# A change to a kernel

A Trainium2 kernel in Tile for eight cores. Each change is traced through the code before it is run; then its result is given, and at the end why.

## The reference

~~~python
import numpy as np
import jax
import jax.numpy as jnp
def _softmax(x, axis=-1):
    return jax.nn.softmax(x, axis=axis)
def _gelu(x):
    return jax.nn.gelu(x, approximate=True)
def _silu(x):
    return jax.nn.silu(x)
def _sigmoid(x):
    return jax.nn.sigmoid(x)
def _layernorm(x, axis=-1, eps=1e-05):
    m = jnp.mean(x, axis=axis, keepdims=True)
    v = jnp.var(x, axis=axis, keepdims=True)
    return (x - m) / jnp.sqrt(v + eps)
def _scatter_add(tgt, idx, src, axis=0):
    return tgt.at[idx].add(src)
def _segment_sum(src, seg, n):
    return jax.ops.segment_sum(src, seg, n)
kernel_name = 'mk_adaln_d1_jaxref_r4_70e246'
def setup_float32(seed: int=0):
    np.random.seed(seed)
    _w = jnp.asarray
    def _L0_attn_setup():
        import jax, jax.numpy as jnp
        import numpy as np
        N_HEADS = 16
        D_MODEL = 256
        SEQ_LEN = 512
        BATCH = 4
        key = jax.random.key(0)
        k1, k2, k3 = jax.random.split(key, 3)
        std = 1.0 / np.sqrt(D_MODEL)
        x = jax.random.normal(k1, (BATCH, SEQ_LEN, D_MODEL), dtype=jnp.float32)
        w_qkv = std * jax.random.normal(k2, (D_MODEL, 3 * D_MODEL), dtype=jnp.float32)
        w_o = std * jax.random.normal(k3, (D_MODEL, D_MODEL), dtype=jnp.float32)
        return {'x': x, 'w_qkv': w_qkv, 'w_o': w_o}
    _L0_attn_in = _L0_attn_setup()
    def _L0_ffn_setup():
        import jax, jax.numpy as jnp
        import numpy as np
        N_EXPERTS = 8
        TOP_K = 2
        D_MODEL = 256
        HIDDEN = 1024
        ROUTED_H = 256
        BATCH, SEQ = (2, 1024)
        key = jax.random.key(0)
        ks = jax.random.split(key, 8)
        std = 0.02
        return {'x': jax.random.normal(ks[0], (BATCH, SEQ, D_MODEL), dtype=jnp.float32), 'w12': std * jax.random.normal(ks[1], (N_EXPERTS, 2 * ROUTED_H, D_MODEL), dtype=jnp.float32), 'w3': std * jax.random.normal(ks[2], (N_EXPERTS, D_MODEL, ROUTED_H), dtype=jnp.float32), 'shared_w1': std * jax.random.normal(ks[3], (HIDDEN, D_MODEL), dtype=jnp.float32), 'shared_w2': std * jax.random.normal(ks[4], (HIDDEN, D_MODEL), dtype=jnp.float32), 'shared_w3': std * jax.random.normal(ks[5], (D_MODEL, HIDDEN), dtype=jnp.float32), 'router_w': std * jax.random.normal(ks[6], (N_EXPERTS, D_MODEL), dtype=jnp.float32), 'expert_bias': jnp.zeros((N_EXPERTS,), dtype=jnp.float32)}
    _L0_ffn_in = _L0_ffn_setup()
    _L0_c = _w((lambda *s: np.random.randn(*s).astype(np.float32) * 0.05)(8, 256))
    _L0_wmod = _w((lambda *s: np.random.randn(*s).astype(np.float32) * 0.05)(256, 6 * 256) * 256 ** (-0.5))
    _d = {'L0_attn_x': _L0_attn_in['x'], 'L0_attn_w_qkv': _L0_attn_in['w_qkv'], 'L0_attn_w_o': _L0_attn_in['w_o'], 'L0_ffn_w12': _L0_ffn_in['w12'], 'L0_ffn_w3': _L0_ffn_in['w3'], 'L0_ffn_shared_w1': _L0_ffn_in['shared_w1'], 'L0_ffn_shared_w2': _L0_ffn_in['shared_w2'], 'L0_ffn_shared_w3': _L0_ffn_in['shared_w3'], 'L0_ffn_router_w': _L0_ffn_in['router_w'], 'L0_ffn_expert_bias': _L0_ffn_in['expert_bias'], 'L0_c': _L0_c, 'L0_wmod': _L0_wmod}
    _x0 = _d['L0_attn_x']
    _d['L0_attn_x'] = jax.random.normal(jax.random.fold_in(jax.random.key(0), 1), (8, 1024, 256), dtype=_x0.dtype)
    del _x0
    return _d
def reference_float32(L0_attn_x, L0_attn_w_qkv, L0_attn_w_o, L0_ffn_w12, L0_ffn_w3, L0_ffn_shared_w1, L0_ffn_shared_w2, L0_ffn_shared_w3, L0_ffn_router_w, L0_ffn_expert_bias, L0_c, L0_wmod):
    def _L0_attn_ref(x, w_qkv, w_o):
        import jax, jax.numpy as jnp
        import numpy as np
        N_HEADS = 16
        D_MODEL = 256
        SEQ_LEN = 512
        BATCH = 4
        *lead, seq_len, d_model = x.shape
        head_dim = d_model // N_HEADS
        qkv = x @ w_qkv
        qkv = qkv.reshape(*qkv.shape[:-1], N_HEADS, 3 * head_dim)
        qkv = jnp.einsum('...Thd->...hTd', qkv)
        q, k, v = jnp.split(qkv, 3, axis=-1)
        scores = jnp.einsum('...hqd,...hkd->...hqk', q, k) / np.sqrt(d_model).astype(x.dtype)
        causal = jnp.tri(seq_len, dtype=bool)
        scores = jnp.where(causal, scores, jnp.asarray(-1e+30, dtype=scores.dtype))
        attn = jax.nn.softmax(scores, axis=-1)
        out = jnp.einsum('...hqk,...hkd->...qhd', attn, v)
        out = out.reshape(*out.shape[:-2], d_model)
        return out @ w_o
    def _L0_ffn_ref(x, w12, w3, shared_w1, shared_w2, shared_w3, router_w, expert_bias):
        import jax, jax.numpy as jnp
        import numpy as np
        N_EXPERTS = 8
        TOP_K = 2
        D_MODEL = 256
        HIDDEN = 1024
        ROUTED_H = 256
        BATCH, SEQ = (2, 1024)
        b, s, d = x.shape
        xf = x.reshape(-1, d)
        shared = jax.nn.silu(xf @ shared_w1.T) * (xf @ shared_w2.T) @ shared_w3.T
        scores = jax.nn.sigmoid(xf @ router_w.T)
        _, top_idx = jax.lax.top_k(scores + expert_bias, TOP_K)
        mask = jax.nn.one_hot(top_idx, N_EXPERTS, dtype=xf.dtype).sum(axis=-2)
        gates = scores * mask
        h12 = jnp.einsum('td,ehd->teh', xf, w12)
        h1, h2 = jnp.split(h12, 2, axis=-1)
        h = jax.nn.silu(h1) * h2 * gates[:, :, None]
        routed = jnp.einsum('teh,edh->td', h, w3)
        return (shared + routed).reshape(b, s, d)
    x = L0_attn_x
    mod = (_silu(L0_c) @ L0_wmod).reshape(L0_c.shape[0], 6, 1, -1)
    sa, ca, ga, sb, cb, gb = (mod[:, 0], mod[:, 1], mod[:, 2], mod[:, 3], mod[:, 4], mod[:, 5])
    ga = (2 * (ga >= 0) - 1) * jnp.maximum(jnp.abs(ga), 0.25)
    gb = (2 * (gb >= 0) - 1) * jnp.maximum(jnp.abs(gb), 0.25)
    h = _layernorm(x, axis=-1) * (1 + ca) + sa
    x = x + ga * _L0_attn_ref(h, L0_attn_w_qkv, L0_attn_w_o)
    h = _layernorm(x, axis=-1) * (1 + cb) + sb
    x = x + gb * _L0_ffn_ref(h, L0_ffn_w12, L0_ffn_w3, L0_ffn_shared_w1, L0_ffn_shared_w2, L0_ffn_shared_w3, L0_ffn_router_w, L0_ffn_expert_bias)
    return x
_drawn_inputs = setup_float32
def setup_float32(seed=0):
    import zlib
    import numpy as np
    out = dict(_drawn_inputs(seed))
    spreads = {'L0_ffn_expert_bias': (0.0, 0.8)}
    factors = {'L0_ffn_w12': 8.0,
     'L0_ffn_w3': 8.0,
     'L0_ffn_shared_w1': 6.794,
     'L0_ffn_shared_w2': 6.728,
     'L0_ffn_shared_w3': 6.709,
     'L0_ffn_router_w': 8.0}
    for name, (base, spread) in spreads.items():
        noise = np.random.default_rng([zlib.crc32(name.encode()), seed]).standard_normal(out[name].shape)
        drawn = base * np.exp(spread * noise) if base else spread * noise
        out[name] = jnp.asarray(drawn.astype(out[name].dtype))
    for name, factor in factors.items():
        out[name] = (out[name] * factor).astype(out[name].dtype)
    return out
def setup_inputs():
    return {k: jnp.asarray(v).astype(jnp.bfloat16) for k, v in setup_float32(0).items()}
def reference(**inputs):
    out = reference_float32(**{k: v.astype(jnp.float32) for k, v in inputs.items()})
    return jax.tree.map(lambda v: v.astype(jnp.bfloat16), out)
~~~

## The kernel

This version passes the check below.

~~~python
from collections import deque
from concourse import mybir
import concourse.bass as bass
BF = mybir.dt.bfloat16
F32 = mybir.dt.float32
U32 = mybir.dt.uint32
ALU = mybir.AluOpType
AF = mybir.ActivationFunctionType
AX = mybir.AxisListType
CORES = ("core_a", "core_b", "hbm")
W = 2304
def input_shard_spec():
    return {
        "L0_attn_x": (CORES, None, None),
        "L0_c": (CORES, None),
        "L0_ffn_w12": (CORES, None, None),
        "L0_ffn_w3": (CORES, None, None),
        "L0_ffn_shared_w1": (CORES, None),
        "L0_ffn_shared_w2": (CORES, None),
        "L0_ffn_shared_w3": (None, CORES),
    }
def kernel(tc, ins, outs):
    nc = tc.nc
    out = outs[0]
    x_d = ins["L0_attn_x"]
    c_d = ins["L0_c"]
    wqkv_d, wo_d = ins["L0_attn_w_qkv"], ins["L0_attn_w_o"]
    w12_d, w3_d = ins["L0_ffn_w12"], ins["L0_ffn_w3"]
    s1_d, s2_d, s3_d = ins["L0_ffn_shared_w1"], ins["L0_ffn_shared_w2"], ins["L0_ffn_shared_w3"]
    rw_d, eb_d, wmod_d = ins["L0_ffn_router_w"], ins["L0_ffn_expert_bias"], ins["L0_wmod"]
    V, S, G, T = nc.vector, nc.scalar, nc.gpsimd, nc.tensor
    ALLC = [list(range(8))]
    with tc.sbuf_pool(name="const", bufs=1) as cp, tc.sbuf_pool(name="work", bufs=3) as wp, \
            tc.sbuf_pool(name="pt", bufs=6) as ptp, tc.sbuf_pool(name="hb", bufs=3) as hbp, \
            tc.tile_pool(name="dram", bufs=1, space=bass.MemoryType.DRAM) as dp, \
            tc.psum_pool(name="ps_sc", bufs=2) as ps_sc, tc.psum_pool(name="ps_o", bufs=1) as ps_o, \
            tc.psum_pool(name="ps_m", bufs=3) as ps_m, \
            tc.manual_schedule(engines={mybir.EngineType.PE, mybir.EngineType.Activation, mybir.EngineType.Pool, mybir.EngineType.DVE}):
        x_sb = cp.tile([128, 8, 256], BF, name="x_sb")
        xv = x_d[0, :, :].rearrange("(t p) d -> p t d", p=128)
        cT = cp.tile([128, 2], BF, name="cT")
        wmod = cp.tile([128, 2, 1536], BF, name="wmod")
        wmv = wmod_d[:, :].rearrange("(k p) n -> p k n", p=128)
        wqkv = cp.tile([128, 2, 16, 48], BF, name="wqkv")
        wn = cp.tile([128, 4, 256], BF, name="wn")
        wn3 = cp.tile([128, 2, 256], BF, name="wn3")
        ws1 = cp.tile([128, 256], BF, name="ws1")
        ws2 = cp.tile([128, 256], BF, name="ws2")
        ws3 = cp.tile([128, 2, 128], BF, name="ws3")
        rw = cp.tile([8, 256], BF, name="rw")
        eb = cp.tile([128, 8], BF, name="eb")
        wo = cp.tile([128, 2, 256], BF, name="wo")
        nc.sync.dma_start(out=x_sb[:, 0:2, :], in_=xv[:, 0:2, :])
        nc.scalar.dma_start(out=cT[:], in_=c_d[0, :].rearrange("(k p) -> p k", p=128))
        nc.sync.dma_start(out=x_sb[:, 2:8, :], in_=xv[:, 2:8, :])
        nc.scalar.dma_start(out=wmod[:, :, 0:512], in_=wmv[:, :, 0:512])
        nc.sync.dma_start(out=wqkv[:], in_=wqkv_d[:, :].rearrange("(k p) (h c) -> p k h c", p=128, h=16))
        nc.sync.dma_start(out=wn[:], in_=w12_d[0, :, :].rearrange("(a p) d -> p a d", p=128))
        nc.sync.dma_start(out=wn3[:], in_=w3_d[0, :, :].rearrange("(a p) d -> p a d", p=128))
        nc.sync.dma_start(out=ws1[:], in_=s1_d[:, :])
        nc.sync.dma_start(out=ws2[:], in_=s2_d[:, :])
        nc.sync.dma_start(out=ws3[:], in_=s3_d[:, :].rearrange("(a p) h -> p a h", p=128))
        nc.sync.dma_start(out=wmod[:, :, 512:1536], in_=wmv[:, :, 512:1536])
        nc.sync.dma_start(out=wo[:], in_=wo_d[:, :].rearrange("(k p) n -> p k n", p=128))
        nc.sync.dma_start(out=rw[:], in_=rw_d[:, :])
        nc.sync.dma_start(out=eb[:], in_=eb_d[:].partition_broadcast(128))
        warm = cp.tile([128, 512], BF, name="warm")
        V.memset(warm[:], 0.0)
        neghalf = cp.tile([128, 2], F32, name="neghalf")
        G.memset(neghalf[:], -0.5)
        ident = cp.tile([128, 128], BF, name="ident")
        G.affine_select(out=ident[:], in_=warm[:, 0:128], pattern=[[-1, 128]], base=0, channel_multiplier=1,
                        compare_op=ALU.not_equal, fill=1.0)
        tload = cp.tile([128, 1], F32, name="tload")
        S.activation(tload[:], warm[:, 0:1], AF.Exp)
        z = cp.tile([128, 8, 256], BF, name="z")
        hT = cp.tile([128, 2, 1024], BF, name="hT", tag="hT")
        wqp = cp.tile([128, 2, 16, 32], BF, name="wqp")
        wkp = cp.tile([128, 2, 16, 32], BF, name="wkp")
        VO = cp.tile([128, 8, 16, 17], BF, name="VO")
        QT = cp.tile([128, 4, 1024], BF, name="QT", tag="QT")
        KT = cp.tile([128, 4, 1024], BF, name="KT")
        AT = cp.tile([128, 2, 1024], BF, name="AT")
        x1 = cp.tile([128, 8, 256], F32, name="x1")
        h2T = cp.tile([128, 2, 1024], BF, name="h2T")
        modc = cp.tile([128, 8], F32, name="modc")
        gabs = cp.tile([128, 512], F32, name="gabs")
        gbc = cp.tile([128, 512], BF, name="gbc")
        wsh = cp.tile([128, W], BF, name="wsh")
        wall = cp.tile([128, 8, W], BF, name="wall")
        gB = [cp.tile([128, 8, 256], BF, name=f"gB{i}") for i in range(2)]
        g_d = dp.tile([4, 8, 256], BF, name="g_d")
        identf = cp.tile([128, 128], F32, name="identf")
        iota8 = cp.tile([128, 2, 8], F32, name="iota8")
        G.memset(wqp[:, :, :, 16:32], 0.0)
        G.memset(wkp[:, :, :, 16:32], 0.0)
        kb = cp.tile([128, 1], F32, name="kb")
        G.memset(kb[:], 0.0)
        for j in range(4):
            G.affine_select(out=kb[:], in_=kb[:], pattern=[[0, 1]], base=-32 * j - 16, channel_multiplier=1,
                            compare_op=ALU.not_equal, fill=1.0)
        sel = cp.tile([128, 4, 128], BF, name="sel")
        G.affine_select(out=sel[:], in_=warm[:].rearrange("p (g c) -> p g c", g=4), pattern=[[128, 4], [1, 128]],
                        base=-16, channel_multiplier=-32, compare_op=ALU.not_equal, fill=1.0)
        mT = cp.tile([128, 1024], BF, name="mT")
        G.memset(mT[:], 0.0)
        bones = cp.tile([128, 4], F32, name="bones")
        G.memset(bones[:], 1.0)
        G.affine_select(out=bones[:], in_=bones[:], pattern=[[-32, 4]], base=0, channel_multiplier=1, compare_op=ALU.is_ge, fill=0.0)
        G.affine_select(out=bones[:], in_=bones[:], pattern=[[32, 4]], base=31, channel_multiplier=-1, compare_op=ALU.is_ge, fill=0.0)
        G.tensor_copy(identf[:], ident[:])
        for e in range(8):
            G.memset(iota8[:, :, e:e + 1], float(e))
        pwm = ps_m.tile([128, 512], F32, name="pwm", tag="m")
        for _ in range(18):
            T.matmul(pwm[:], warm[:, 0:128], warm[:], start=True, stop=True)
        sF = cp.tile([128, 2], F32, name="sF")
        S.activation(sF[:], cT[:], AF.Exp, scale=-1.0)
        for k in range(2):
            S.copy(wqp[:, k, :, 0:16], wqkv[:, k, :, 0:16])
            S.copy(wkp[:, k, :, 0:16], wqkv[:, k, :, 16:32])
        V.tensor_scalar_add(sF[:], sF[:], 1.0)
        V.reciprocal(sF[:], sF[:])
        V.tensor_tensor(out=sF[:], in0=sF[:], in1=cT[:], op=ALU.mult)
        sT = cp.tile([128, 2, 2], BF, name="sT")
        V.tensor_copy(sT[:, 0, :], sF[:])
        V.tensor_tensor(out=sT[:, 1, :], in0=sF[:], in1=sT[:, 0, :], op=ALU.subtract)
        def mod_cols(cols, base):
            pm = ps_m.tile([128, 512], F32, name="pm", tag="m")
            for i, col in enumerate(cols):
                for k in range(2):
                    T.matmul(pm[:, i:i + 1], wmod[:, k, col:col + 128], sT[:, 0, k:k + 1], start=(k == 0), stop=(k == 1))
            V.tensor_copy(modc[:, base:base + 2], pm[:, 0:2])
            V.tensor_scalar_add(modc[:, base + 2:base + 4], pm[:, 2:4], 1.0)
        def ln_stats(src, tp):
            mv = wp.tile([128, 2, 2], F32, name="mv", bufs=4)
            for u in range(2):
                st = wp.tile([128, 6], F32, name="st")
                V.bn_stats(out=st[:], in_=src[:, 2 * tp + u, :])
                V.bn_aggr(out=mv[:, u, :], in_=st[:])
            rs = wp.tile([128, 2], F32, name="rs", bufs=4)
            G.tensor_scalar(out=rs[:], in0=mv[:, :, 1], scalar1=1e-5, scalar2=None, op0=ALU.add)
            G.tensor_tensor(out=rs[:], in0=rs[:], in1=neghalf[:], op=ALU.pow)
            return mv, rs
        lns = {}
        def ln1(tp):
            mv, rs = lns[tp]
            for u in range(2):
                t = 2 * tp + u
                V.tensor_scalar(out=z[:, t, :], in0=x_sb[:, t, :], scalar1=mv[:, u, 0:1], scalar2=rs[:, u:u + 1],
                                op0=ALU.subtract, op1=ALU.mult)
        def proj_t(zt, hdst):
            pt = ps_m.tile([128, 2, 256], BF, name="pt", tag="m")
            for u in range(2):
                for k in range(2):
                    T.transpose(pt[:, k, 128 * u:128 * u + 128], zt[:, u, 128 * k:128 * k + 128], ident[:])
            for k in range(2):
                V.tensor_scalar(out=hdst[:, k, :], in0=pt[:, k, :], scalar1=modc[:, 2 + k:3 + k],
                                scalar2=modc[:, k:k + 1], op0=ALU.mult, op1=ALU.add)
        def proj_qk(hsrc, g, mrows, qdst, kdst, k_act):
            pq = ps_m.tile([128, 2, 256], F32, name="pq", tag="m")
            if mrows is not None:
                T.matmul(pq[:].rearrange("p i q -> p (i q)"), warm[:, 0:128], warm[:], start=True, stop=True)
            for i, wsrc in enumerate((wqp, wkp)):
                for k in range(2):
                    T.matmul(pq[:, i, :], wsrc[:, k, 4 * g:4 * g + 4, :].rearrange("p h c -> p (h c)"),
                             hsrc[:, k, :], start=(k == 0), stop=(k == 1 and (i == 1 or mrows is None)))
                if i == 0 and mrows is not None:
                    T.matmul(pq[:, 0, :], sel[:, g, :], mrows, start=False, stop=True)
            V.tensor_copy(qdst, pq[:, 0, :])
            if k_act:
                S.activation(kdst, pq[:, 1, :], AF.Identity, bias=kb[:])
            else:
                V.tensor_scalar(out=kdst, in0=pq[:, 1, :], scalar1=kb[:], scalar2=None, op0=ALU.add)
        def proj_v(b):
            pv = ps_m.tile([128, 2, 16, 16], F32, name="pv", tag="m")
            if b:
                T.matmul(pv[:].rearrange("p u h c -> p (u h c)"), warm[:, 0:128], warm[:], start=True, stop=True)
            for u in range(2):
                t = 2 * b + u
                for k in range(2):
                    T.matmul(pv[:, u], hT[:, k, 128 * t:128 * t + 128], wqkv[:, k, :, 32:48],
                             start=(k == 0), stop=(k == 1))
            if b:
                V.tensor_copy(VO[:, 2 * b:2 * b + 2, :, 0:16].rearrange("p t h c -> p (t h) c"),
                              pv[:].rearrange("p t h c -> p (t h) c"))
            else:
                S.copy(VO[:, 2 * b:2 * b + 2, :, 0:16].rearrange("p t h c -> p (t h) c"),
                       pv[:].rearrange("p t h c -> p (t h) c"))
        def proj(b):
            ts = slice(256 * b, 256 * b + 256)
            proj_t(z[:, 2 * b:2 * b + 2, :], hT[:, :, ts])
            yield 270, 1000
            for g in range(4):
                proj_qk(hT[:, :, ts], g, mT[:, ts], QT[:, g, ts], KT[:, g, ts], False)
                yield 655, 0
            proj_v(b)
            yield 525, 0
        def gram():
            pgs = []
            for wsrc in (wqp, wkp):
                pg = ps_m.tile([128, 4, 128], F32, name="pgr", tag="m")
                for g in range(4):
                    for k in range(2):
                        w = wsrc[:, k, 4 * g:4 * g + 4, :].rearrange("p h c -> p (h c)")
                        T.matmul(pg[:, g, :], w, w, start=(k == 0), stop=(k == 1))
                pgs.append(pg)
            return pgs
        def bound(pgs):
            gq = x1[:, 0:2, :].rearrange("p a d -> p (a d)").rearrange("p (g c) -> p g c", g=4)
            V.tensor_tensor(out=gq.rearrange("p g (j c) -> p g j c", j=4), in0=pgs[0][:].rearrange("p g (j c) -> p g j c", j=4),
                            in1=bones[:, None, :, None].to_broadcast([128, 4, 4, 32]), op=ALU.mult)
            V.tensor_tensor(out=gq, in0=gq, in1=pgs[1][:], op=ALU.mult)
            yield
            rr = wp.tile([128, 4], F32, name="rr", bufs=1)
            V.tensor_reduce(out=rr[:], in_=gq, axis=AX.X, op=ALU.add)
            pm = ps_m.tile([128, 512], F32, name="pmx", tag="m")
            for c in range(4):
                T.matmul(pm[0:1, 128 * c:128 * c + 128], modc[:, c:c + 1], identf[:], start=True, stop=True)
            yield
            pn = ps_m.tile([128, 512], F32, name="pnx", tag="m")
            for g in range(4):
                T.matmul(pn[0:1, 4 * g:4 * g + 4], rr[:, g:g + 1], bones[:], start=True, stop=True)
            aa = wp.tile([1, 8], F32, name="aa", bufs=1)
            V.tensor_reduce(out=aa[:, 0:2], in_=pm[0:1, :].rearrange("p (i c) -> p i c", i=2), axis=AX.X, op=ALU.max,
                            apply_absolute_value=True)
            V.tensor_tensor(out=aa[:, 2:3], in0=aa[:, 0:1], in1=aa[:, 1:2], op=ALU.add)
            V.tensor_tensor(out=aa[:, 3:4], in0=aa[:, 2:3], in1=aa[:, 2:3], op=ALU.mult)
            V.tensor_reduce(out=aa[:, 4:5], in_=pn[0:1, 0:16], axis=AX.X, op=ALU.max)
            V.tensor_tensor(out=aa[:, 5:6], in0=aa[:, 3:4], in1=aa[:, 3:4], op=ALU.mult)
            fi = cp.tile([1, 1], mybir.dt.int32, name="fi")
            V.tensor_scalar(out=fi[:], in0=aa[:, 4:5], scalar1=aa[:, 5:6], scalar2=75.0 ** 2 / 256.0, op0=ALU.mult, op1=ALU.is_ge)
            flags.append(fi[0:1, 0:1])
        def row_max():
            flat = x1[:].rearrange("p t d -> p (t d)")
            msk, mrow = flat[:, 0:1920], flat[:, 1920:2048].rearrange("p (h t) -> p h t", t=8)
            nm = AT[:, 0, 0:128].rearrange("p (h t) -> p h t", t=8)
            zz, hh = h2T[:, 0, 0:512].rearrange("p (u d) -> p u d", u=2), h2T[:, 0, 512:1024].rearrange("p (k n) -> p k n", k=2)
            qs = h2T[:, 1, 0:512].rearrange("p (g q) -> p g q", g=4)
            G.memset(msk, 0.0)
            G.affine_select(out=msk, in_=msk, pattern=[[-1, 1920]], base=896, channel_multiplier=1, compare_op=ALU.is_ge, fill=-1e30)
            with tc.For_i(0, 4, 1) as b:
                xs = wp.tile([128, 2, 256], BF, name="xs", tag="at")
                V.tensor_copy(xs[:], x_sb[:, bass.ds(2 * b, 2), :])
                mv, rs = ln_stats(xs, 0)
                for u in range(2):
                    V.tensor_scalar(out=zz[:, u, :], in0=xs[:, u, :], scalar1=mv[:, u, 0:1], scalar2=rs[:, u:u + 1],
                                    op0=ALU.subtract, op1=ALU.mult)
                proj_t(zz, hh)
                for g in range(4):
                    proj_qk(hh, g, None, QT[:, g, bass.ds(256 * b, 256)], KT[:, g, bass.ds(256 * b, 256)], False)
            with tc.For_i(0, 8, 1) as t:
                V.tensor_copy(qs, QT[:, :, bass.ds(128 * t, 128)])
                for h in range(16):
                    g, j = h // 4, h % 4
                    sc = ps_sc.tile([128, 1024], F32, name="scm", tag="sc")
                    for k0 in range(0, 1024, 512):
                        T.matmul(sc[:, k0:k0 + 512], qs[32 * j:32 * j + 32, g, :],
                                 KT[32 * j:32 * j + 32, g, k0:k0 + 512], start=True, stop=True)
                    V.tensor_tensor(out=sc[:], in0=sc[:], in1=msk[:, bass.ds(896 - 128 * t, 1024)], op=ALU.add)
                    V.tensor_reduce(out=mrow[:, h, bass.ds(t, 1)], in_=sc[:], axis=AX.X, op=ALU.max)
            V.tensor_scalar_mul(nm, mrow, -1.0)
            for t in range(8):
                pmt = ps_m.tile([16, 128], BF, name="pmt", tag="m")
                T.transpose(pmt[:], nm[:, :, t], ident[:])
                V.tensor_copy(mT[0:16, 128 * t:128 * t + 128], pmt[:])
            for g in range(4):
                proj_qk(hT[:, :, 0:256], g, mT[:, 0:256], QT[:, g, 0:256], KT[:, g, 0:256], False)
        lns[0] = ln_stats(x_sb, 0)
        lns[1] = ln_stats(x_sb, 1)
        mod_cols([0, 128, 256, 384], 0)
        ln1(0)
        def weights():
            blocks = []
            for k in range(2):
                for a in range(4):
                    blocks.append((wn[:, a, 128 * k:128 * k + 128], 512 * k + 128 * a))
            for hc in range(2):
                for a in range(2):
                    blocks.append((wn3[:, a, 128 * hc:128 * hc + 128], 1024 + 256 * hc + 128 * a))
            for k in range(2):
                blocks.append((ws1[:, 128 * k:128 * k + 128], 1536 + 128 * k))
            for k in range(2):
                blocks.append((ws2[:, 128 * k:128 * k + 128], 1792 + 128 * k))
            for a in range(2):
                blocks.append((ws3[:, a, :], 2048 + 128 * a))
            for q in range(0, 18, 12):
                nb = min(12, 18 - q)
                pw = ps_sc.tile([128, 2048], BF, name="pwt", tag="sc")
                for i in range(nb):
                    T.transpose(pw[:, 128 * i:128 * i + 128], blocks[q + i][0], ident[:])
                c0 = blocks[q][1]
                S.copy(wsh[:, c0:c0 + 128 * nb], pw[:, 0:128 * nb])
                yield 330, 0
            with tc.collective(replica_groups=ALLC, shared_outs=[wall[:]], sems=1) as cc:
                cc.remote_dma_broadcast_einops(wall[:], wsh[:], remote_sem=cc.sems[0], repeat="R p f -> S p R f")
                cc.wait_inc(cc.sems[0], 16, acquire=[wall[:]])
        gb2 = cp.tile([128, 256], BF, name="gb2")
        rwT = cp.tile([128, 2, 8], F32, name="rwT")
        sB = cp.tile([128, 2, 2, 128], BF, name="sB")
        G.tensor_copy(sB[:].rearrange("p a k n -> p (a k) n"),
                      sT[:].rearrange("p a (k o) -> p (a k) o", o=1).to_broadcast([128, 4, 128]))
        def gating():
            mod_cols([768, 896, 1024, 1152], 4)
            yield 250, 0
            pg = ps_m.tile([128, 512], F32, name="pg", tag="m")
            for i, col in enumerate([512, 1280]):
                for q in range(4):
                    T.matmul(pg[:, 256 * i:256 * i + 256], sB[:, q // 2, q % 2, :], wmod[:, q % 2, col:col + 256],
                             start=(q == 0), stop=(q == 3))
            sg = x1[:, 6:8, :].rearrange("p a d -> p (a d)")
            V.tensor_scalar(out=sg, in0=pg[:], scalar1=0.0, scalar2=2.0, op0=ALU.is_ge, op1=ALU.mult)
            V.tensor_scalar_add(sg, sg, -1.0)
            S.activation(gabs[:], pg[:], AF.Abs)
            yield 1050, 700
            V.scalar_tensor_tensor(out=gbc[:], in0=gabs[:], scalar=0.25, in1=sg, op0=ALU.max, op1=ALU.mult)
            yield 0, 700
            V.tensor_tensor(out=wo[:], in0=wo[:], in1=gbc[:, None, 0:256].to_broadcast([128, 2, 256]), op=ALU.mult)
            V.tensor_scalar_mul(gb2[:], gbc[:, 256:512], 0.5)
            yield 0, 0
            pr = ps_m.tile([128, 2, 8], BF, name="pr", tag="m")
            for k in range(2):
                T.transpose(pr[:, k, :], rw[:, 128 * k:128 * k + 128], ident[0:8, 0:8])
            V.tensor_copy(rwT[:], pr[:])
            poolq.append(fold())
            yield 100, 0
        def fold():
            for r in range(0, 8, 2):
                V.tensor_tensor(out=wall[:, r:r + 2, 2048:2304], in0=wall[:, r:r + 2, 2048:2304],
                                in1=gb2[:, None, :].to_broadcast([128, 2, 256]), op=ALU.mult)
                yield
            for r in range(8):
                w3 = wall[:, r, 1024:1536].rearrange("p (i d) -> p i d", i=2)
                V.tensor_tensor(out=w3, in0=w3, in1=gb2[:, None, :].to_broadcast([128, 2, 256]), op=ALU.mult)
                yield
        steps = [(b, g, ktp) for b in range(4) for g in range(4) for ktp in range(b + 1)]
        tiles, po, ats = {}, {}, {}
        def qk(s, half=None):
            b, g, ktp = s
            diag = ktp == b
            halves = (0, 1) if half is None else (half,)
            scs = {a: ps_sc.tile([128, 2, 512], F32, name="sc", tag="sc") for a in halves}
            for kk in range(2):
                kt = 2 * ktp + kk
                q0 = 256 * b + (128 if diag and kk else 0)
                n = 256 * b + 256 - q0
                for a in halves:
                    for j in (2 * a, 2 * a + 1):
                        T.matmul(scs[a][:, j % 2, 256 * kk:256 * kk + n], KT[32 * j:32 * j + 32, g, 128 * kt:128 * kt + 128],
                                 QT[32 * j:32 * j + 32, g, q0:q0 + n], start=True, stop=True)
            ncol = 384 if diag else 512
            for a in halves:
                p = ptp.tile([128, 2, 512], BF, name="ptile", tag="pt")
                S.activation(p[:, :, 0:ncol], scs[a][:, :, 0:ncol], AF.Exp, scale=1.0 / 16.0)
                if diag:
                    pd = p[:].rearrange("p j (a c) -> p j a c", c=256)[:, :, :, 0:128]
                    G.affine_select(out=pd, in_=pd, pattern=[[0, 2], [0, 2], [1, 128]],
                                    base=0, channel_multiplier=-1, compare_op=ALU.is_ge, fill=0.0)
                tiles.setdefault(s, []).append(p)
        def pv(s):
            b, g, ktp = s
            diag = ktp == b
            first = ktp == 0
            if first:
                po[b, g] = ps_o.tile([128, 2, 4, 17], F32, name="po", tag="o")
                if b not in ats:
                    ats[b] = wp.tile([128, 2, 256], BF, name="at")
            o, ps = po[b, g], tiles.pop(s)
            for j in range(4):
                for kk in range(2):
                    kt = 2 * ktp + kk
                    for u in range(2):
                        if diag and kk and u == 0:
                            continue
                        c0 = 256 * kk + (128 * u if not (diag and kk) else 0)
                        T.matmul(o[:, u, j, :], ps[j // 2][:, j % 2, c0:c0 + 128], VO[:, kt, 4 * g + j, :],
                                 start=first, stop=(kt == 2 * b + u), skip_group_check=True)
                        first = False
            if diag:
                at = ats[b]
                rc = wp.tile([128, 2, 4], F32, name="rc")
                V.reciprocal(rc[:], o[:, :, :, 16])
                V.tensor_tensor(out=at[:, :, 64 * g:64 * g + 64].rearrange("p u (j d) -> p u j d", j=4),
                                in0=o[:, :, :, 0:16],
                                in1=rc[:].rearrange("p u (j o) -> p u j o", o=1).to_broadcast([128, 2, 4, 16]),
                                op=ALU.mult)
        gT3 = cp.tile([128, 256], BF, name="gT3")
        G.memset(gT3[:], 0.0)
        def post(b):
            at = ats[b]
            cs = slice(256 * b, 256 * b + 256)
            yield 0, (900, 900, 900, 2000)[b]
            pa = ps_m.tile([128, 2, 256], BF, name="pa", tag="m")
            for u in range(2):
                for k in range(2):
                    T.transpose(pa[:, k, 128 * u:128 * u + 128], at[:, u, 128 * k:128 * k + 128], ident[:])
            V.tensor_copy(AT[:, :, cs], pa[:])
            yield 330, 1200
            pw = ps_m.tile([128, 2, 256], F32, name="pw", tag="m")
            for u in range(2):
                t = 2 * b + u
                for k in range(2):
                    T.matmul(pw[:, u, :], AT[:, k, 128 * t:128 * t + 128], wo[:, k, :], start=(k == 0), stop=(k == 1))
            V.tensor_tensor(out=x1[:, 2 * b:2 * b + 2, :], in0=pw[:], in1=x_sb[:, 2 * b:2 * b + 2, :], op=ALU.add)
            mv, rs = ln_stats(x1, b)
            yield 525, 3800
            zf = wp.tile([128, 2, 256], F32, name="zf", bufs=2)
            for u in range(2):
                V.tensor_scalar(out=zf[:, u, :], in0=x1[:, 2 * b + u, :], scalar1=mv[:, u, 0:1], scalar2=rs[:, u:u + 1],
                                op0=ALU.subtract, op1=ALU.mult)
            yield 0, 1900
            pt = ps_m.tile([128, 2, 256], F32, name="ptf", tag="m")
            for u in range(2):
                for k in range(2):
                    T.transpose(pt[:, k, 128 * u:128 * u + 128], zf[:, u, 128 * k:128 * k + 128], identf[:])
            h2f = wp.tile([128, 2, 256], F32, name="h2f", bufs=2)
            for k in range(2):
                V.tensor_scalar(out=h2f[:, k, :], in0=pt[:, k, :], scalar1=modc[:, 6 + k:7 + k],
                                scalar2=modc[:, 4 + k:5 + k], op0=ALU.mult, op1=ALU.add)
                if st["tail"]:
                    S.activation(h2T[:, k, cs], pt[:, k, :], AF.Identity, scale=modc[:, 6 + k:7 + k], bias=modc[:, 4 + k:5 + k])
            if not st["tail"]:
                G.tensor_copy(h2T[:, :, cs], h2f[:])
            bulk.append(ffn(b, 0))
            yield 660, 3000
            pl = ps_m.tile([128, 2, 8], F32, name="pl", tag="m")
            for u in range(2):
                for k in range(2):
                    T.matmul(pl[:, u, :], h2f[:, k, 128 * u:128 * u + 128], rwT[:, k, :], start=(k == 0), stop=(k == 1))
            sc8 = wp.tile([128, 2, 8], F32, name="sc8")
            S.activation(sc8[:], pl[:], AF.Tanh, scale=0.5)
            yield 270, 600
            V.tensor_scalar(out=sc8[:], in0=sc8[:], scalar1=0.5, scalar2=0.5, op0=ALU.mult, op1=ALU.add)
            bi = wp.tile([128, 2, 8], F32, name="bi")
            V.tensor_tensor(out=bi[:], in0=sc8[:], in1=eb[:, None, :].to_broadcast([128, 2, 8]), op=ALU.add)
            mx = wp.tile([128, 2, 8], F32, name="mx")
            ix = wp.tile([128, 2, 8], U32, name="ix")
            for u in range(2):
                V.max_with_indices(out_max=mx[:, u, :], out_indices=ix[:, u, :], in_=bi[:, u, :])
            ixf = wp.tile([128, 2, 2], F32, name="ixf")
            V.tensor_copy(ixf[:], ix[:, :, 0:2])
            m0 = wp.tile([128, 2, 8], F32, name="m0")
            m1 = wp.tile([128, 2, 8], F32, name="m1")
            V.tensor_tensor(out=m0[:], in0=iota8[:], in1=ixf[:, :, 0:1].to_broadcast([128, 2, 8]), op=ALU.is_equal)
            V.tensor_tensor(out=m1[:], in0=iota8[:], in1=ixf[:, :, 1:2].to_broadcast([128, 2, 8]), op=ALU.is_equal)
            V.tensor_tensor(out=m0[:], in0=m0[:], in1=m1[:], op=ALU.add)
            ga = wp.tile([128, 2, 8], BF, name="ga")
            V.tensor_tensor(out=ga[:], in0=m0[:], in1=sc8[:], op=ALU.mult)
            yield 0, 3400
            pgt = ps_m.tile([8, 256], BF, name="pgt", tag="m")
            for u in range(2):
                T.transpose(pgt[:, 128 * u:128 * u + 128], ga[:, u, :], ident[:])
            gT = wp.tile([8, 256], BF, name="gT") if b < 3 else gT3[0:8, :]
            V.tensor_copy(gT[:], pgt[:])
            if b < 3:
                nc.sync.dma_start(out=g_d[b, :, :], in_=gT[:])
                nc.sync.dma_start(out=gB[b % 2][:], in_=g_d[b, :, :].partition_broadcast(128))
                yield 100, 5000
            else:
                yield 100, 400
                for e in range(0, 8, 2):
                    pgb = ps_m.tile([128, 2, 256], F32, name="pgb", tag="m")
                    for i in range(2):
                        T.matmul(pgb[:, i, :], ident[:, e + i:e + i + 1].to_broadcast([128, 128]), gT3[:], start=True, stop=True)
                    S.copy(gB[b % 2][:, e:e + 2, :], pgb[:])
                    yield 270, 0
            xq.extend((b, r) for r in range(8))
            prefetch(2)
            bulk.append(ffn(b, 1))
            bulk.append(ffn(b, 2))
        mine = cp.tile([128, 8, 256], BF, name="mine")
        every = cp.tile([128, 4, 8, 512], BF, name="every")
        xgs, xq, live = {}, deque(), [0]
        def gated(b, r):
            xg = hbp.tile([128, 2, 256], BF, name="xg", bufs=4)
            G.tensor_tensor(out=xg[:], in0=h2T[:, :, 256 * b:256 * b + 256],
                            in1=gB[b % 2][:, None, r, :].to_broadcast([128, 2, 256]), op=ALU.mult)
            xgs[b, r] = xg
        def prefetch(n):
            while xq and live[0] < n:
                gated(*xq.popleft())
                live[0] += 1
        def final_sum(py, b, u0, u1):
            ts = slice(2 * b + u0, 2 * b + u1)
            V.tensor_tensor(out=mine[:, ts, :], in0=py[:, u0:u1, :], in1=x1[:, ts, :], op=ALU.add)
        def send(b, u0, u1):
            ts = slice(2 * b + u0, 2 * b + u1)
            dst = every[:, b, :, 256 * u0:256 * u1]
            with tc.collective(replica_groups=ALLC, shared_outs=[dst], sems=1) as cc:
                cc.remote_dma_broadcast_einops(dst, mine[:, ts, :].rearrange("p t d -> p (t d)"),
                                               remote_sem=cc.sems[0], repeat="R p f -> S p R f")
                cc.wait_inc(cc.sems[0], 16, acquire=[dst])
            for u in range(u0, u1):
                t0 = 256 * b + 128 * u
                nc.sync.dma_start(out=out[:, t0:t0 + 128, :].rearrange("r p d -> p r d"), in_=every[:, b, :, 256 * u:256 * u + 256])
        def ffn(b, kind):
            cs = slice(256 * b, 256 * b + 256)
            hh = hbp.tile([128, 8, 256], BF, name="hh8", bufs=2)
            def cols_of(n):
                if kind:
                    r, i = 4 * (kind - 1) + n // 2, n % 2
                    if i == 0:
                        prefetch(3)
                        live[0] -= 1
                    return r, [[512 * k + 256 * h + 128 * i for k in range(2)] for h in range(2)], xgs[b, r]
                return n, [[1536 + 256 * h + 128 * k for k in range(2)] for h in range(2)], h2T[:, :, cs]
            def first_layer(ph, n):
                r, cols, second = cols_of(n)
                for h in range(2):
                    for k in range(2):
                        T.matmul(ph[:, h, :], wall[:, r, cols[h][k]:cols[h][k] + 128], h2T[:, k, cs] if h == 0 else second[:, k, :],
                                 start=(k == 0), stop=(k == 1))
            n = 0
            while n < 8:
                if st["tail"] and n in (0, 3, 6):
                    ph = ps_sc.tile([128, 2, 2, 256], F32, name="ph2", tag="sc")
                    first_layer(ph[:, 0], n)
                    first_layer(ph[:, 1], n + 1)
                    sl = hbp.tile([128, 2, 256], BF, name="sl", bufs=2)
                    S.activation(sl[:], ph[:, :, 0, :], AF.Silu)
                    V.scalar_tensor_tensor(out=hh[:, n:n + 2, :], in0=sl[:], scalar=2.0, in1=ph[:, :, 1, :], op0=ALU.mult, op1=ALU.mult)
                    n += 2
                    yield 1050, 0
                    continue
                ph = ps_m.tile([128, 2, 256], F32, name="ph", tag="m")
                if st["b"] < 2:
                    T.matmul(ph[:].rearrange("p i q -> p (i q)"), warm[:, 0:128], warm[:], start=True, stop=True)
                first_layer(ph, n)
                if st["tail"]:
                    sl = hbp.tile([128, 256], BF, name="sl1", tag="th")
                    S.activation(sl[:], ph[:, 0, :], AF.Silu)
                    V.scalar_tensor_tensor(out=hh[:, n, :], in0=sl[:], scalar=2.0, in1=ph[:, 1, :], op0=ALU.mult, op1=ALU.mult)
                    n += 1
                    yield 525, 0
                    continue
                th = hbp.tile([128, 256], BF, name="th", tag="th")
                S.activation(th[:], ph[:, 0, :], AF.Tanh, scale=0.5)
                uu = hbp.tile([128, 256], BF, name="uu")
                V.scalar_tensor_tensor(out=uu[:], in0=th[:], scalar=1.0, in1=ph[:, 0, :], op0=ALU.add, op1=ALU.mult)
                V.tensor_tensor(out=hh[:, n, :], in0=uu[:], in1=ph[:, 1, :], op=ALU.mult)
                n += 1
                yield 525, 0
            def out_part():
                py = ps_m.tile([128, 2, 256], F32, name="py", tag="m")
                for u in range(2):
                    if u and kind == 2 and b == 3:
                        py = ps_m.tile([128, 2, 256], F32, name="py", tag="m")
                    out_u(py, u)
                    yield 1050, 0
                ts = slice(2 * b, 2 * b + 2)
                if kind < 2:
                    V.tensor_tensor(out=x1[:, ts, :], in0=py[:], in1=x1[:, ts, :], op=ALU.add)
                elif b < 3:
                    final_sum(py, b, 0, 2)
                    yield None
                    send(b, 0, 2)
            def out_u(py, u):
                for n in range(8):
                    w = wall[:, n, 2048:2304]
                    if kind:
                        r, i = 4 * (kind - 1) + n // 2, n % 2
                        w = wall[:, r, 1024 + 256 * i:1280 + 256 * i]
                    T.matmul(py[:, u, :], hh[:, n, 128 * u:128 * u + 128], w, start=(n == 0), stop=(n == 7))
                if kind == 2 and b == 3:
                    final_sum(py, b, u, u + 1)
                    send(b, u, u + 1)
            outq.append([2, out_part()])
        chain, bulk, poolq, outq = deque(), deque(), deque(), deque()
        st = dict(tail=False, now=0.0, acc=0.0, ready=0.0)
        def step_chain():
            try:
                cost, delay = next(chain[0])
            except StopIteration:
                chain.popleft()
                cost, delay = 0, 0
            st["now"] += cost
            st["acc"] -= cost
            st["ready"] = st["now"] + delay
        def step_bulk():
            q = bulk
            if outq and (outq[0][0] <= 0 or not bulk):
                q = outq
            try:
                r = next(q[0] if q is bulk else q[0][1])
                if r is None:
                    q[0][0] = 5
                    q.append(q.popleft())
                cost = r[0] if r else 0
                if q is bulk:
                    for o in outq:
                        o[0] -= 1
            except StopIteration:
                q.popleft()
                cost = 0
            st["now"] += cost
            st["acc"] -= cost
        def fill(budget):
            st["acc"] += budget
            while st["acc"] > 0:
                if chain and st["ready"] <= st["now"]:
                    step_chain()
                elif bulk or outq:
                    step_bulk()
                else:
                    st["acc"] = 0.0
        def finish(gen):
            while gen in bulk:
                step_bulk()
        def dummies(n):
            pd = ps_m.tile([128, 512], F32, name="pdm", tag="m")
            for _ in range(n):
                T.matmul(pd[:], warm[:, 0:128], warm[:], start=True, stop=True)
        def tick():
            while chain and st["ready"] <= st["now"]:
                step_chain()
        def attend():
            n = len(steps)
            qk(steps[0])
            dummies(3)
            for i in range(n):
                b = steps[i][0]
                st["b"] = b
                t0 = st["now"]
                split = b < 2
                if i + 1 < n:
                    if steps[i + 1][0] != b:
                        finish(gens[b + 1])
                    qk(steps[i + 1], 0 if split else None)
                    st["now"] += 400
                    tick()
                if i > 0:
                    pv(steps[i - 1])
                    if b != steps[i - 1][0]:
                        chain.append(post(b - 1))
                    st["now"] += 500
                    tick()
                if split and i + 1 < n:
                    qk(steps[i + 1], 1)
                if poolq and i > 7:
                    try:
                        next(poolq[0])
                    except StopIteration:
                        poolq.popleft()
                a0 = st["now"]
                fill((1200,1300,1300,1300)[b])
                if split and st["now"] - a0 < 600:
                    dummies(3)
                st["now"] = max(st["now"], t0 + 1900)
                tick()
            pv(steps[n - 1])
            st["b"] = 4
        flags = []
        t0 = slice(0, 256)
        pgs = gram()
        bd = bound(pgs)
        next(bd)
        proj_t(z[:, 0:2, :], hT[:, :, t0])
        next(bd)
        wgen = weights()
        next(wgen)
        for _ in bd:
            pass
        for g in range(3):
            proj_qk(hT[:, :, t0], g, None, QT[:, g, t0], KT[:, g, t0], True)
        G.memset(VO[:, :, :, 16:17], 1.0)
        ln1(1)
        for _ in wgen:
            pass
        proj_qk(hT[:, :, t0], 3, None, QT[:, 3, t0], KT[:, 3, t0], True)
        proj_v(0)
        flag = nc.values_load(flags[0], min_val=0, max_val=1)
        dummies(8)
        with tc.If(flag != 0, preferred_fallthrough_block=False):
            row_max()
        gens = {b: proj(b) for b in range(1, 4)}
        bulk.append(gens[1])
        def rest():
            lns[2] = ln_stats(x_sb, 2)
            yield 0, 1500
            ln1(2)
            yield 0, 0
            lns[3] = ln_stats(x_sb, 3)
            yield 0, 1500
            ln1(3)
            yield 0, 0
        chain.append(gating())
        st["ready"] = st["now"] + 2500
        chain.append(rest())
        bulk.append(gens[2])
        bulk.append(gens[3])
        attend()
        chain.append(post(3))
        st["tail"] = True
        while chain or bulk or outq:
            if chain and (st["ready"] <= st["now"] or not (bulk or outq)):
                step_chain()
            else:
                step_bulk()
~~~

## The check

Each version is built for the chip and then run in the instruction-level simulator with its race detector on. The run must end, and the outputs must be finite and agree with the reference within bounds. A version can fail by a data race, a semaphore race, a deadlock, NaN or inf, wrong values, a read of memory that it has not written, or a refusal by the build. The simulator fills memory that was never written with NaN and refuses most reads of bytes that still belong to an earlier tile. Tile gives a tile its slot at its first write; tiles of one tag take their slots in the order in which the code first writes them, while other ready work may be reordered; a deadlock over slots is found when the kernel is built. The race detector takes semaphore waits and drains, with what follows from them, as order. Queue order serves between TensorE's matmuls and transposes, except in the row-tile case below; on another engine it does not order a compute instruction's write after an earlier compute instruction's read, whatever the distance. It also counts as data races, when nothing orders them, two engines on one PSUM bank and 32-partition quadrant, reads included; two matmuls from different row tiles of one tiling mode into one bank and quadrant; and two Pool instructions in which different Q7 cores both read or both write the same 16 partitions, the cores being counted from each operand's start partition. A wait on an engine's compute instruction covers its earlier compute instructions. Most reads of SBUF or PSUM bytes last written under another tensor's name are refused, padding included.

## Change 1, to the kernel above

~~~diff
--- before.py
+++ after.py
@@ -157,6 +157,15 @@
             for k in range(2):
                 V.tensor_scalar(out=hdst[:, k, :], in0=pt[:, k, :], scalar1=modc[:, 2 + k:3 + k],
                                 scalar2=modc[:, k:k + 1], op0=ALU.mult, op1=ALU.add)
+        hts = set()
+        def proj_x(b):
+            if b not in hts:
+                hts.add(b)
+                if b > 1 and b not in lns:
+                    lns[b] = ln_stats(x_sb, b)
+                if b > 1:
+                    ln1(b)
+                proj_t(z[:, 2 * b:2 * b + 2, :], hT[:, :, 256 * b:256 * b + 256])
         def proj_qk(hsrc, g, mrows, qdst, kdst, k_act):
             pq = ps_m.tile([128, 2, 256], F32, name="pq", tag="m")
             if mrows is not None:
@@ -189,8 +198,9 @@
                        pv[:].rearrange("p t h c -> p (t h) c"))
         def proj(b):
             ts = slice(256 * b, 256 * b + 256)
-            proj_t(z[:, 2 * b:2 * b + 2, :], hT[:, :, ts])
-            yield 270, 1000
+            if b not in hts:
+                proj_x(b)
+                yield 270, 0
             for g in range(4):
                 proj_qk(hT[:, :, ts], g, mT[:, ts], QT[:, g, ts], KT[:, g, ts], False)
                 yield 655, 0
@@ -668,6 +678,7 @@
             pass
         proj_qk(hT[:, :, t0], 3, None, QT[:, 3, t0], KT[:, 3, t0], True)
         proj_v(0)
+        proj_x(1)
         flag = nc.values_load(flags[0], min_val=0, max_val=1)
         dummies(8)
         with tc.If(flag != 0, preferred_fallthrough_block=False):
@@ -675,14 +686,16 @@
         gens = {b: proj(b) for b in range(1, 4)}
         bulk.append(gens[1])
         def rest():
-            lns[2] = ln_stats(x_sb, 2)
+            if 2 not in lns:
+                lns[2] = ln_stats(x_sb, 2)
             yield 0, 1500
-            ln1(2)
-            yield 0, 0
-            lns[3] = ln_stats(x_sb, 3)
+            proj_x(2)
+            yield 270, 0
+            if 3 not in lns:
+                lns[3] = ln_stats(x_sb, 3)
             yield 0, 1500
-            ln1(3)
-            yield 0, 0
+            proj_x(3)
+            yield 270, 0
         chain.append(gating())
         st["ready"] = st["now"] + 2500
         chain.append(rest())
~~~

### Trace

Step 1, the hunks in order.
(a) New `hts` set and `proj_x(b)`. It may call `ln_stats` (work tags `mv`, `st`, `rs`), `ln1` (writes `z`) and `proj_t` (PSUM tag `m`, writes `hT` columns 256b to 256b+255).
(b) `proj(b)` calls `proj_x(b)` only if b is not in `hts`; the yield becomes 270, 0.
(c) `proj_x(1)` is placed after `proj_v(0)` and before `nc.values_load` and the `tc.If`.
(d) `rest()` calls `proj_x(2)` and `proj_x(3)` in place of `ln1`, guards `ln_stats`, and yields 270.
No shape, pool, semaphore or remote transfer changes.

Step 2, names and closures. `proj_x` uses `lns`, `ln_stats`, `ln1`, `proj_t`, `z` and `hT`; all are bound above it. Inside `ln_stats`, `st` is a local tile, so the later dict `st` does not clash. Calling `proj_x` from the generators adds no late binding. Closed.

Step 3, block 1. Are `z[:, 2:4, :]` and `modc[:, 0:4]` written before the early call? `ln1(1)` stands before the `for _ in wgen` loop and writes t = 2 and 3 from `lns[1]`. `mod_cols([0, 128, 256, 384], 0)` writes columns 0 to 3, and `proj_t` reads only `modc[:, 2 + k:3 + k]` and `modc[:, k:k + 1]`, that is 0 to 3. `ident` is written at the start by Pool. So `hT[:, :, 256:512]` receives complete data, and `gens[1]`, finding 1 in `hts`, begins at `proj_qk`.

Step 4, does the conditional block disturb that data? `row_max` writes `x1`, `AT`, `h2T`, `QT`, `KT`, `mT`. Its own normalised tokens go to `zz` and `hh`, which are views of `h2T`, not `z` or `hT`. Its last loop reads `hT[:, :, 0:256]` only. Neither `lns` nor `hts` is touched while that body is traced, so the Python state is the same whether or not the branch is taken at run time. Columns 256 to 511 of `hT` survive it.

Had `proj_x` first been called inside the `tc.If`, the record in `hts` would describe work that may not run. It is called outside, at the line before `flag = nc.values_load(...)`, so that does not arise.

Step 5, blocks 2 and 3, by cases. Case A: `rest` reaches block 2 first. It sets `lns[2]`, yields, then `proj_x(2)` adds 2, skips the statistics, runs `ln1(2)` and `proj_t`. When `gens[2]` starts, it goes straight to `proj_qk`.
Case B: `gens[2]` starts before `rest`. `proj_x(2)` computes `lns[2]`, `z`, `hT`; later `rest` skips the statistics, and `proj_x(2)` returns at `if b not in hts`.
Case C: `rest` has set `lns[2]` and is in its 1500 delay when `gens[2]` starts. `b not in lns` is false, so the stored tiles are used; `rest` then finds 2 in `hts`.
Block 3 follows the same three cases. In every one `z` is written once, before the transposes in code order, and `hT` once, before `proj_qk` and `proj_v`. The old code needed `ln1(2)` to come before `gens[2]` by timing alone; that reliance is gone.

Step 6, bookkeeping. `step_chain` unpacks two values; `yield 270, 0` gives two. `step_bulk` uses `r[0]`, so the second number of `proj`'s yield never mattered. `finish(gens[1])` loops until that generator leaves `bulk`; with one yield fewer it still ends by StopIteration. At the last `finish`, before b = 3, `gens[3]` computes its own data if `rest` was late.

Step 7, slots of `mv` and `rs`, 4 each. Allocations run `lns[0]`, `lns[1]`, one inside the `row_max` loop body, then `lns[2]`, `lns[3]`, then those of `post`. Can a tile be wanted while four earlier ones await reads that stand later in the code? `lns[0]` and `lns[1]` are read by `ln1(0)` and `ln1(1)` before the branch. After it, at most `lns[2]` and `lns[3]` wait together: `chain` is a queue, with `gating`, then `rest`, then `post(0)`, and `step_chain` runs `chain[0]` only. So `post(0)`'s statistics come after `rest` is done, and both tiles have been read by then. No cycle.

Step 8, PSUM tag `m`, 3 slots of one bank each. The tile `pt` is [128, 2, 256] in bfloat16, 1 KiB per partition, written by four transposes and read by two VectorE operations within one `proj_t` call, with no yield between. Could a tile held across a yield block it? `py` in `out_part` is such a tile, but ffn generators are appended from `post(0)` on, after `rest` has ended and both `proj_x` calls are done. `pg` in `gating` is last read before its first yield that follows its writes. At `proj_x(1)` the earlier `m` tiles (`pgs`, `pmx`, `pnx`, those of `proj_qk` and `proj_v` among them) have all their readers above. Not a deadlock.

Step 9, bits in the bank. The PSUM page says that a transpose of 2-byte elements clears the bank's bits and overwrites. Pools pad each tile to a bank, so the clear touches only `pt`'s own bank. The innermost runs are 128 elements, even, and unit-step, so each element lands at its own address.

Step 10, a race between engines? `hT` is written by VectorE and read by TensorE; `z` the other way; `rs` goes from Pool to VectorE. All these are tile accesses whose dependencies the scheduler records and waits for, and `pt`'s bank goes from TensorE to VectorE the same way. `proj_x(1)`'s VectorE neighbours are `proj_v(0)`'s and `proj_qk`'s evacuations, in different tiles and columns. The `proj_x` calls inside `tick()` fall between whole `qk` or `pv` calls; `po` lies in its own pool `ps_o`, so an open accumulation there is not shared.

Step 11, can an in-order stall become a cycle? Case B makes VectorE wait on Pool's `pow` with no delay, behind Pool's `affine_select` on `pd`, which waits on ScalarE's Exp and TensorE's scores. Each of these stands earlier in the code, so every wait points backward. It costs time only.

Step 12, operands. Every added instruction is an existing call with the same shapes; Pool touches only SBUF `mv` and `rs`. Values are the same arithmetic on the same bytes.

Step 13, weighing. No fault was found. The riskiest new access is the read of `hT[:, :, 256:512]` by `gens[1]` after the branch; it is closed by `proj_x(1)` standing before `values_load` and by `row_max` using `h2T` for its scratch. Next is the double entry for blocks 2 and 3, closed by `if b not in hts`. The forecast is that the version passes; the remaining doubt is the timing-driven interleaving.

Verdict before the run: it passes the check (chance of passing: 91 in 100).

### Result

The version passed the check.

## Why change 1 passed

A near version produced NaN or inf:

~~~text
concourse.bass_interp.WorkerFailure: Worker process crashed during simulation: 1 (exit code 1), 2 (exit code 1), 3 (exit code 1), 4 (exit code 1), 6 (exit code 1), 7 (exit code 1), 8 (exit code 1)
Worker 1 raised bass_rust.NonfiniteError: pt_861 has 32768 nan elements, 100%
(The other workers' errors are in this exception's `raised`, and on stderr.)
~~~

From that version to this one:

~~~diff
--- before.py
+++ after.py
@@ -162,4 +162,8 @@
             if b not in hts:
                 hts.add(b)
+                if b > 1 and b not in lns:
+                    lns[b] = ln_stats(x_sb, b)
+                if b > 1:
+                    ln1(b)
                 proj_t(z[:, 2 * b:2 * b + 2, :], hT[:, :, 256 * b:256 * b + 256])
         def proj_qk(hsrc, g, mrows, qdst, kdst, k_act):
@@ -683,14 +687,12 @@
         bulk.append(gens[1])
         def rest():
-            lns[2] = ln_stats(x_sb, 2)
+            if 2 not in lns:
+                lns[2] = ln_stats(x_sb, 2)
             yield 0, 1500
-            ln1(2)
-            yield 0, 800
             proj_x(2)
             yield 270, 0
-            lns[3] = ln_stats(x_sb, 3)
+            if 3 not in lns:
+                lns[3] = ln_stats(x_sb, 3)
             yield 0, 1500
-            ln1(3)
-            yield 0, 800
             proj_x(3)
             yield 270, 0
~~~

The weak place is the generator order. `bulk` starts `gens[2]` and `gens[3]` by budget, while `rest` advances in `chain` by delays, so `proj(2)` or `proj(3)` can call `proj_x` before `rest` has normalised that block.

In the near version `proj_x` only added b to `hts` and called `proj_t(z[:, 2 * b:2 * b + 2, :], ...)`; `ln1(2)` and `ln1(3)` stood in `rest` alone. The transposes were then issued ahead of any write to that block of `z`, and no dependency can point back to a write that comes later in the code.

The message fits: `pt` is `proj_t`'s tile, and one read `pt[:, k, :]` is 128 × 256 = 32768 elements, all NaN, so both token tiles of the block were unwritten. It names no block; the printed costs give block 2, since at i = 3 `fill` starts `gens[2]` with `now` at 7835, while `rest` is held before `ln1(2)` until 7910.

Here `if b > 1: ln1(b)` stands directly before `proj_t`, with `if b > 1 and b not in lns:` supplying the statistics, so whichever generator arrives first writes `z`. Block 1 is covered by `ln1(1)` before `proj_x(1)`. The deciding rule is the check's: the simulator fills memory that was never written with NaN. The kernel before change 1 kept the order by timing only: `proj(1)` still held its own `proj_t` and `yield 270, 1000`.

On a chip. No chip run of this version is shown, and a pass in the simulator leaves that open.

The trace in hindsight. The forecast was right. Step 5 decided it, though step 13 ranked that place second; by the printed costs block 2 falls under case C, since `rest` has set `lns[2]` and is in its 1500 delay when `gens[2]` starts.

Step 10 is false in "`z` the other way": `ln1` writes `z` on VectorE and `T.transpose` reads it, the same direction as `hT`. It is false again in "`proj_x(1)`'s VectorE neighbours are `proj_v(0)`'s": for b = 0 `proj_v` takes the `else` arm, `S.copy`, on ScalarE; the VectorE neighbour is the `V.tensor_copy(qdst, ...)` of `proj_qk`.

Step 12 is false in "Pool touches only SBUF `mv` and `rs`": the `pow` also reads `neghalf`, in SBUF too. None of these alters the outcome.

The pass settles step 13's doubt about the timing-driven interleaving for the issued order only; the `row_max` arm of step 4 is not shown as run.

To carry over. When a change lets either of two cost-driven generators issue a consumer first, check that the producer is issued inside the same guarded call, and not in only one of the generators.
